# A change to a kernel

A Trainium2 kernel in raw Bass. Each change is traced through the code before it is run; then its result is given, and at the end why.

## The inputs

From the reference program:

~~~python
kernel_name = 'mk_gnn_preln_d4_gnn_r8_3beef2'
~~~

The reference program's inputs, by name, type and shape:

~~~text
x: float32 [6250, 64]
src: int32 [200000]
dst: int32 [200000]
edge_attr_16: float32 [200000, 16]
edge_attr_64: float32 [200000, 64]
L0_gnn_W_l: float32 [64, 64]
L0_gnn_b_l: float32 [64]
L0_gnn_W_r: float32 [64, 64]
L0_gnn_b_r: float32 [64]
L0_gnn_W_e: float32 [16, 64]
L0_gnn_att: float32 [4, 16]
L0_gnn_bias: float32 [64]
L0_gnn_gamma: float32 [64]
L0_gnn_beta: float32 [64]
L1_gnn_W1: float32 [64, 64]
L1_gnn_W2: float32 [64, 64]
L1_gnn_W3: float32 [64, 64]
L1_gnn_W4: float32 [64, 1]
L2_gnn_M_W: float32 [64, 128]
L2_gnn_M_b: float32 [64]
L2_gnn_U_W: float32 [64, 128]
L2_gnn_U_b: float32 [64]
L3_gnn_W: float32 [64, 64]
L3_gnn_b: float32 [64]
~~~

## The kernel

This version passes the check below. Parts that the changes do not touch are left out, as marked.

~~~python
from contextlib import ExitStack
import concourse.bass as bass
from concourse import mybir
F32 = mybir.dt.float32
BF16 = mybir.dt.bfloat16
I32 = mybir.dt.int32
F16 = mybir.dt.float16
ALU = mybir.AluOpType
ACT = mybir.ActivationFunctionType
AX_X = mybir.AxisListType.X
P = 128
D = 64
N = 6250
NT = (N + P - 1) // P
NP = NT * P
E = 200000
HEADS, C = 4, 16
G = 8
NCH = 1568
# ... lines 20 to 36 stand in the diff
NQ = GB // GQ
NBT = NCH // GB
W0 = D + HEADS + 1
APART = 2.0 ** 100
ZW = 1056
ZB = 14
ZR = (EP + NP) * D // (P * ZW * ZB)
BN_EPS = 1e-5
OUTSIDE = 1.0e6
ROUND = 1.5 * 2.0 ** 23
PT7 = 7
PIECE = NT // PT7
class Names:
    pass
class InOrder:
    def __init__(self, eng, sem, base=0):
        self.eng, self.sem, self.base, self.n = eng, sem, base, 0
    def __call__(self, ins):
        self.n += 1
        ins.then_inc(self.sem, 1)
        self.eng.wait_ge(self.sem, self.base + self.n)
def repeat(eng, n, turn):
    turn(0)
    with eng.Fori(1, n) as i:
        turn(i)
def wait_reuse(eng, sem, value):
    if not (isinstance(value, int) and value == 0):
        eng.wait_ge(sem, value)
class Stage:
    def __init__(self, nc, name):
        self.nc, self.name, self.ctx, self.sems = nc, name, ExitStack(), []
    def __enter__(self):
        return self
    def __exit__(self, *a):
        if self.sems and a[0] is None:
            with self.nc.Block() as block:
# ... lines 73 to 90 left out
def constants(nc, g, top):
    g.ident = top.sb("ident", [P, P])
# ... lines 93 to 99 left out
    with Stage(nc, "const") as st:
# ... lines 101 to 103 left out
        with st.block() as block:
            @block.gpsimd
            def _(pool):
                step = InOrder(pool, s_pool)
                step(pool.memset(g.ident[:, :], 0.0))
                step(pool.affine_select(out=g.ident[:, :], in_=g.ident[:, :], compare_op=ALU.not_equal, fill=1.0,
# ... lines 110 to 132 left out
        step = InOrder(dve, s_dve)
# ... lines 134 to 147 left out
def node_table(nc, g, name, src, w, width, bias_row, outs, norm=True, after=None):
    with Stage(nc, name) as st:
# ... lines 150 to 152 left out
        pt = [st.ps(f"pt{k}", [P, 512]) for k in range(2)]
        pw = [st.ps(f"pw{k}", [P, 512]) for k in range(2)]
        s_ln, s_act, s_h = st.sem("ln"), st.sem("act"), st.sem("h")
        s_w, s_one, s_t, s_tc, s_m, s_mc, s_o = (st.sem(k) for k in ("w", "one", "t", "tc", "m", "mc", "o"))
# ... lines 157 to 163 left out
        with st.block() as block:
# ... lines 165 to 178 left out
            def _(pe):
                for n, r in enumerate(tg):
                    if n >= 2:
                        pe.wait_ge(s_tc, n - 1)
                    for k, t in enumerate(r):
                        mm = nc.tensor.transpose(pt[n % 2][0:D, k * P:(k + 1) * P], src[:, t, :], g.ident[:, :])
                    mm.then_inc(s_t, 1)
                K = D if bias_row is None else D + 1
                pe.wait_ge(s_w, 16 if bias_row is None else 32)
                pe.wait_ge(s_one, 1)
                pe.wait_ge(s_tc, len(tg))
                for n, r in enumerate(wg):
                    if n >= 2:
                        pe.wait_ge(s_mc, n - 1)
                    for k, t in enumerate(r):
                        mm = nc.tensor.matmul(pw[n % 2][:, k * width:(k + 1) * width], hT[0:K, t * P:(t + 1) * P],
                                              ws[0:K, :], start=True, stop=True)
                    mm.then_inc(s_m, 1)
            @block.vector
            def _(dve):
                for n, r in enumerate(tg):
                    dve.wait_ge(s_t, n + 1)
                    nc.vector.tensor_copy(hT[0:D, r[0] * P:(r[-1] + 1) * P], pt[n % 2][0:D, 0:len(r) * P])\
                        .then_inc(s_tc, 1)
# ... lines 203 to 209 left out
def segment_ends(nc, g, top):
# ... lines 211 to 215 left out
    with Stage(nc, "ends") as st:
        last_i = st.sb("last_i", [P, NCH], I32)
# ... lines 218 to 227 left out
        with st.block() as block:
            @block.sync
            def _(sp):
                sp.dma_start(last_i[:, :], g.d["last"].partition_broadcast(P)).then_inc(s_l, 16)
                sp.wait_ge(s_l, 16)
            @block.vector
            def _(dve):
                step = InOrder(dve, s_d)
                dve.wait_ge(s_l, 16)
                step(nc.vector.tensor_copy(last[:, :], last_i[:, :]))
# ... lines 238 to 275 left out
def expand_rows(nc, g, st, res):
    TB = NCH // 14
# ... lines 278 to 293 left out
    with st.block() as block:
# ... lines 295 to 307 left out
        def _(dve):
# ... lines 309 to 320 left out
            step(v.tensor_scalar(src[:, :], src[:, :], 7, None, ALU.logical_shift_right))
# ... lines 322 to 335 left out
        def _(pe):
            def turn(i):
                for k in range(R):
                    pe.wait_ge(s_oh, i * (2 * R) + (2 * k + 2))
                    for j in range(J):
                        mm = nc.tensor.matmul(ph[:, 0:NT], ohl[k][:, j // 2, :, j % 2], ohr[k][:, j // 2, :, j % 2],
                                              start=isinstance(i, int) and i * R + k + j == 0, stop=False,
                                              skip_group_check=True)
                    mm.then_inc(s_hm, 1)
# ... lines 345 to 365 left out
def edge_loop(nc, g):
    R, GH = 2, GB * HEADS
    SL = R * NQ
    TURNS = NBT // R
    LAST = NBT - 1
    with Stage(nc, "att") as st:
# ... lines 372 to 376 left out
        acc = [[st.sb(f"acc{c}_{b}", [P, LO], BF16) for b in range(CR)] for c in range(CH)]
        msg = st.sb("msg", [P, GB, W0])
        with Stage(nc, "attc") as sc:
# ... lines 380 to 382 left out
            with sc.block() as block:
# ... lines 384 to 396 left out
                def _(dve):
                    nc.vector.memset(we[:, :], 0.0).then_inc(s_one, 1)
                    nc.vector.memset(msg[:, :, :], 1.0).then_inc(s_one, 1)
                    for c in range(CH):
                        nc.vector.memset(acc[c][CR - 1][:, :], 0.0).then_inc(s_one, 1)
# ... lines 402 to 412 left out
        S = [st.sb(f"S{s}", [P, GB, P]) for s in range(R)]
# ... lines 414 to 423 left out
        ohv = [[st.sb(f"ohv{c}_{h}", [P, CJ, P, 2], BF16) for h in range(2)] for c in range(CH)]
        ohl = [[st.sb(f"ohl{c}_{h}", [P, CJ // 2, LO, 2], BF16) for h in range(2)] for c in range(CH)]
        pl = [st.ps(f"pl{k}", [P, 512]) for k in range(2)]
        pt = st.ps("pt", [P, 512])
        pm = st.ps("pm", [P, 512])
        pc = [[st.ps(f"pc{c}_{b}", [P, 512]) for b in range(2)] for c in range(CH)]
        LT = pt[0:GH, 0:P]
        exb = xb[:, 0:GH].rearrange("p (h c) -> p c h", h=HEADS)
        topb = xb[:, GH:2 * GH].rearrange("p (h c) -> p c h", h=HEADS)
        s_step, s_go = st.sem("step"), st.sem("go")
# ... lines 434 to 441 left out
        s_oh, s_mm, s_acc = ([st.sem(f"{k}{c}") for c in range(CH)] for k in ("oh", "mm", "acc"))
        s_st = [[st.sem(f"st{c}_{b}") for b in range(CR)] for c in range(CH)]
        def known(n, under):
            return isinstance(n, int) and n < under
        with st.block() as block:
            @block.sync
            def _(sp):
                def turn(i):
                    for m in range(CB * CJ):
                        for c in range(CH):
                            row = sp.value_load(g.flush[0:1, bass.ds(i * (CB * CJ) + (c * CI + m), 1)])
                            sp.wait_ge(s_acc[c], i * (CB * CJ) + (m + 1))
                            sp.dma_start(g.A[bass.ds(row, P), :], acc[c][m % CR][:, :],
                                         bounds_check="skip_entire_dma").then_inc(s_st[c][m % CR], 16)
                turns(sp, TURNS, turn)
                for c in range(CH):
                    for b in range(CR):
                        sp.wait_ge(s_st[c][b], 16 * (CI // CR))
# ... lines 460 to 476 left out
            def _(pe):
                def item(i, t, c, m):
                    n = i * (CB * CJ) + (t * CJ + m)
                    h = t % 2
                    if m == 0:
                        pe.wait_ge(s_oh[c], i * (2 * CB) + (2 * t + 2))
# ... lines 483 to 487 left out
                    nc.tensor.matmul(pc[c][m % 2][:, 0:LO], ohv[c][h][:, m, :, 1], acc[c][(t * CJ + m - 1) % CR][:, :],
                                     start=False, stop=True).then_inc(s_mm[c], 1)
# ... lines 490 to 498 left out
                    pe.wait_ge(s_xe[k], i * (16 * R) + (16 * (t // NQ) + 16))
                def expand(t, j):
                    k = t % NQ
                    mm = nc.tensor.matmul(pl[k % 2][:, j * D:(j + 1) * D], S[t // NQ][:, k * GQ + j, :], xe[k][:, j, :],
                                          start=False, stop=j == GQ - 1, skip_group_check=True)
                    if j == GQ - 1:
                        mm.then_inc(s_pl, 1)
                def scores(b, s):
                    wait_reuse(pe, s_xb, b)
                    pe.wait_ge(s_L, b + 1)
                    nc.tensor.transpose(LT, L[s][:, :, :].rearrange("p h c -> p (h c)"), g.ident[:, :]).then_inc(s_LT, 1)
                def back(b):
                    pe.wait_ge(s_exp, b + 1)
                    nc.tensor.transpose(pt[:, P:P + GH], ex[:, :], g.ident[0:GH, 0:GH])
                    nc.tensor.transpose(pt[:, P + GH:P + 2 * GH], top_[:, :], g.ident[0:GH, 0:GH]).then_inc(s_back, 1)
                def sums(b, s, q, js):
                    n = b * NQ + q
                    if js[0] == 0:
                        wait_reuse(pe, s_ev, n)
                        pe.wait_ge(s_exm, b + 1)
                        pe.wait_ge(s_msg, n + 1)
                    for j in js:
                        mm = nc.tensor.matmul(pm[:, j * W0:(j + 1) * W0], S[s][:, q * GQ + j, :],
                                              msg[:, q * GQ + j, :], start=True, stop=True)
                    if js[-1] == GQ - 1:
                        mm.then_inc(s_sum, 1)
                def turn(i):
                    for t in range(SL):
                        s, k = divmod(t, NQ)
                        b = i * R + s
                        first, second = not known(b, 1), not known(b, 2)
                        if k == 1 and first:
                            scores(b - 1, 1 - s)
                        for m in range(CJ):
                            if t < CB:
                                for c in range(CH):
# ... lines 535 to 543 stand in the diff
                                sums(b - 1, 1 - s, m // 3, range(0, 4) if m % 3 == 0 else range(4, GQ))
                            if k < 2 and second and m in (0, 1):
                                sums(b - 2, s, 2 + k, range(0, 4) if m == 0 else range(4, GQ))
                turns(pe, TURNS, turn)
                for q in (2, 3):
                    sums(LAST - 1, (LAST - 1) % R, q, range(GQ))
                scores(LAST, LAST % R)
                back(LAST)
                for q in range(NQ):
                    sums(LAST, LAST % R, q, range(GQ))
            @block.vector
            def _(dve):
                v = nc.vector
                def same(i, t):
                    s, k = divmod(t, NQ)
                    n = i * SL + t
                    if not known(n, SL):
                        dve.wait_ge(s_sum, n + (1 - SL))
                    dve.wait_ge(s_dall[k], i * (16 * R) + (16 * s + 16))
                    v.tensor_tensor(S[s][:, k * GQ:(k + 1) * GQ, :], dall[k][:, :, :],
                                    spread(dst[:, bass.ds(i * (R * GB) + t * GQ, GQ)].unsqueeze(2), [P, GQ, P]),
                                    ALU.is_equal).then_inc(s_S, 1)
                def items(i, t, c):
                    h = t % 2
                    n0 = i * (CB * CJ) + (c * CI + t * CJ)
                    if not known(i, 1) or t >= 2:
                        dve.wait_ge(s_mm[c], i * (CB * CJ) + ((t - 1) * CJ if t >= 2 else -t * CJ))
                    v.tensor_tensor(ohv[c][h][:, :, :, :], spread(c_row2[:, :, :].unsqueeze(1), [P, CJ, P, 2]),
                                    spread(g.vals[:, bass.ds(n0, CJ), :].unsqueeze(2), [P, CJ, P, 2]), ALU.is_equal)\
                        .then_inc(s_oh[c], 1)
                    v.tensor_tensor(ohl[c][h][:, :, :, :], spread(c_lo2[:, :, :].unsqueeze(1), [P, CJ // 2, LO, 2]),
                                    spread(g.lo[:, bass.ds(n0, CJ)].rearrange("p (j two) -> p j two", two=2).unsqueeze(2),
                                           [P, CJ // 2, LO, 2]), ALU.is_equal).then_inc(s_oh[c], 1)
                def logits(i, n, b, s, k):
                    step = InOrder(dve, s_step, n * 3 + (b * 4 + (4 if k else 0)))
                    dve.wait_ge(s_pl, n + 1)
                    dve.wait_ge(s_gl[s][k], i * (16 * GQ) + 16 * GQ)
                    v.tensor_tensor(t1[:, :, :], pl[k % 2][:, 0:GQ * D].rearrange("p (c d) -> p c d", d=D),
                                    gl[s][:, k * GQ:(k + 1) * GQ, :], ALU.add).then_inc(s_t1, 1)
                    dve.wait_ge(s_t1, n + 1)
                    step(v.scalar_tensor_tensor(out=t2[:, :, :], in0=t1[:, :, :], scalar=0.2, in1=t1[:, :, :],
                                                op0=ALU.mult, op1=ALU.max))
                    step(v.tensor_tensor(t2[:, :, :], t2[:, :, :], spread(att[:, :].unsqueeze(1), [P, GQ, D]),
                                         ALU.mult))
                    step(v.tensor_reduce(L[s][:, :, k * GQ:(k + 1) * GQ].rearrange("p h g -> p g h"),
                                         t2[:, :, :].rearrange("p g (h c) -> p g h c", c=C), AX_X, ALU.add))
                    if k == NQ - 1:
                        dve.sem_inc(s_L, 1)
                def softmax(b, n):
                    step = InOrder(dve, s_step, n * 3 + (b * 4 + 4))
                    dve.wait_ge(s_ends, b * (16 * HEADS) + 16 * HEADS)
                    step(v.tensor_tensor(apart[:, :], ends[:, 0:P + 1], ends[:, 1:P + 2], ALU.subtract))
                    step(v.tensor_scalar(apart[:, :], apart[:, :], APART, None, ALU.mult))
                    dve.wait_ge(s_LT, b + 1)
                    wait_reuse(dve, s_exp, b)
                    step(v.tensor_tensor_scan(fw[:, :], apart[:, 0:P], LT, -BIG, ALU.add, ALU.max))
                    wait_reuse(dve, s_back, b)
                    step(v.tensor_tensor_scan(top_[:, ::-1], apart[:, 1:P + 1][:, ::-1], fw[:, ::-1], -BIG,
                                              ALU.add, ALU.max))
                    v.tensor_tensor(fw[:, :], LT, top_[:, :], ALU.subtract).then_inc(s_sub, 1)
                def messages(b, s):
                    wait_reuse(dve, s_sum, b * NQ)
                    dve.wait_ge(s_xb, b + 1)
                    for k in range(NQ):
                        v.tensor_tensor(
                            msg[:, k * GQ:(k + 1) * GQ, 0:D].rearrange("p g (h c) -> p g h c", c=C),
# ... lines 610 to 612 left out
                def turn(i):
                    for t in range(SL):
# ... lines 615 to 617 left out
                        if t < CB:
# ... lines 619 to 635 left out
            def _(act):
# ... lines 637 to 662 left out
                def by_edge(b, s, i):
# ... lines 664 to 669 left out
                    nc.scalar.activation(xb[:, :], pt[:, P:P + 2 * GH], ACT.Copy).then_inc(s_xb, 1)
# ... lines 671 to 673 left out
                def keep_sums(b, s, q):
                    act.wait_ge(s_sum, b * NQ + (q + 1))
                    nc.scalar.activation(o[s][:, q * GQ:(q + 1) * GQ, 0:W0],
                                         pm[:, 0:GQ * W0].rearrange("p (c w) -> p c w", w=W0), ACT.Copy).then_inc(s_ev, 1)
                    if q == NQ - 1:
                        act.wait_ge(s_ev, b * NQ + NQ)
                        act.wait_ge(s_top, b + 1)
                        act.dma_start(g.tot0[:, bass.ds(b * GB, GB), :], o[s][:, :, :]).then_inc(s_out[s], 16)
                def count(i, t, c, m):
                    n, times = t * CJ + m, CB * CJ // CR
                    wait_reuse(act, s_st[c][n % CR], i * (16 * times) + 16 * (n // CR))
                    act.wait_ge(s_mm[c], i * (CB * CJ) + (n + 1))
                    nc.scalar.activation(acc[c][n % CR][:, :], pc[c][m % 2][:, 0:LO], ACT.Copy).then_inc(s_acc[c], 1)
                def turn(i):
                    if known(i, 1):
                        load_index(0, 0, 0)
                        load_index(1, 1, 0)
                        load_ends(0)
                        for n in range(3):
                            load_dst(n, n)
                            load_group(n, n, 0, 0)
                    final = isinstance(i, int) and i == TURNS - 1
                    for t in range(SL):
                        s, k = divmod(t, NQ)
                        b = i * R + s
                        first, second = not known(b, 1), not known(b, 2)
                        if not (final and t + 3 >= SL):
                            load_dst(i * SL + (t + 3), (k + 3) % NQ)
                        if k == 2 and first:
                            weights(b - 1)
                        for m in range(CJ):
                            if t < CB:
                                for c in range(CH):
                                    count(i, t, c, m)
                            if m == 1 and not (final and t + 3 >= SL):
                                load_group(i * SL + (t + 3), (k + 3) % NQ, s, i)
                            if k == 2 and first and m == 2:
                                by_edge(b - 1, 1 - s, i + (s - 1))
                            if k == 2 and first and m == 3:
                                load_ends(b)
                            if k == 1 and m == 4 and first and not (final and s == 1):
                                load_index(b + 1, 1 - s, i * (16 * GQ) + (0 if s == 0 else 16 * GQ))
                            if k == 3 and first and m in (2, 5):
                                keep_sums(b - 1, 1 - s, m // 3)
                            if k < 2 and second and m == 3:
                                keep_sums(b - 2, s, 2 + k)
                turns(act, TURNS, turn)
                keep_sums(LAST - 1, 0, 2)
                keep_sums(LAST - 1, 0, 3)
                weights(LAST)
                by_edge(LAST, 1, TURNS - 1)
                for q in range(NQ):
                    keep_sums(LAST, 1, q)
                for s in range(R):
                    act.wait_ge(s_out[s], 16 * TURNS)
        old = st.sb("old", [P, LO], BF16)
        s_old, s_sm, s_join = (st.sem(k) for k in ("old", "sm", "join"))
        with st.block() as block:
            @block.sync
            def _(sp):
                row = sp.value_load(g.joinw[0:1, 0:1], min_val=0, max_val=(NW - 1) * P)
                sp.dma_start(old[:, :], g.A[bass.ds(row, P), :]).then_inc(s_old, 16)
                sp.wait_ge(s_sm, 1)
                sp.dma_start(g.A[bass.ds(row, P), :], old[:, :]).then_inc(s_join, 16)
                sp.wait_ge(s_join, 16)
            @block.vector
            def _(dve):
                dve.wait_ge(s_old, 16)
                nc.vector.scalar_tensor_tensor(out=old[:, :], in0=acc[0][CR - 1][:, :], scalar=g.joink[:, 0:1],
                                               in1=old[:, :], op0=ALU.mult, op1=ALU.add).then_inc(s_sm, 1)
def sum_chunks(nc, g, name, wb):
    with Stage(nc, name) as st:
        R, RB = 2, 4
        KB, TB = 4, 4
        blocks = [range(q, min(q + KB, NT)) for q in range(0, NT, KB)]
        NK = len(blocks)
        halves = (range(0, (NK + 1) // 2), range((NK + 1) // 2, NK))
        dst_i = st.sb("dst_i", [P, NCH], I32)
        dst = st.sb("dst", [P, NCH])
        wbs = st.sb("wbs", [D, D])
        eye = st.sb("eye", [P, P], BF16)
        ixs = [st.sb(f"ixs{s}", [P, G], I32) for s in range(RB)]
        dall = [st.sb(f"dall{s}", [P, G, P], I32) for s in range(RB)]
        ea = [st.sb(f"ea{s}", [D, G * P]) for s in range(RB)]
        S = [st.sb(f"S{s}", [P, G, P]) for s in range(RB)]
# ... lines 759 to 766 left out
        pt = [st.ps(f"pt{k}", [P, 512]) for k in range(TB)]
        s_c, s_k, s_one, s_go, s_tp, s_tv = (st.sem(k) for k in ("c", "k", "one", "go", "tp", "tv"))
        s_msg, s_mm, s_ev, s_a, s_st, s_mb, s_t1 = (
            [st.sem(f"{k}{s}") for s in range(R)] for k in ("msg", "mm", "ev", "a", "st", "mb", "t1"))
# ... lines 771 to 776 left out
        with st.block() as block:
# ... lines 778 to 784 left out
            def _(dve):
                nc.vector.tensor_copy(eye[:, :], g.ident[:, :]).then_inc(s_one, 1)
# ... lines 787 to 796 left out
        with st.block() as block:
# ... lines 798 to 816 left out
            def _(dve):
                def body(u, dt, b, n, h):
                    for s in range(R):
                        c0 = u * (R * G) + s * G
                        q = h * R + s
                        wait_earlier(dve, s_mm[s], u)
# ... lines 823 to 833 left out
            def _(pe):
                def body(u, dt, b, n, h):
                    for s in range(R):
                        wait_reuse(pe, s_t1[s], u)
                        pe.wait_ge(s_ea[h * R + s], dt * 16 + 16)
                        for j in range(G):
                            mm = nc.tensor.matmul(pb[s][:, j, :], ea[h * R + s][:, j * P:(j + 1) * P], wbs[:, :],
                                                  start=True, stop=True)
                        mm.then_inc(s_mb[s], 1)
                    if h == 0:
                        pe.wait_ge(s_a[b], n * 16 + 16)
                    for k in halves[h]:
# ... lines 846 to 848 left out
                        for m, q in enumerate(blocks[k]):
                            mm = nc.tensor.matmul(pt[k % TB][:, m * P:(m + 1) * P], a[b][:, q * P:(q + 1) * P],
                                                  eye[:, :], start=True, stop=True)
                        mm.then_inc(s_tp, 1)
                    for s in range(R):
# ... lines 854 to 856 left out
                        for j in range(G):
                            mm = nc.tensor.matmul(pm[s][:, j, :], S[h * R + s][:, j, :], msg[h * R + s][:, j, :],
                                                  start=True, stop=True)
                        mm.then_inc(s_mm[s], 1)
                steps(pe, body)
            @block.scalar
            def _(act):
                def body(u, dt, b, n, h):
                    if h == 0:
                        wait_reuse(act, s_st[b], n * 16)
                    for k in halves[h]:
                        r = blocks[k]
                        act.wait_ge(s_tp, dt * NK + (k + 1))
                        nc.scalar.activation(at[b][:, r[0]:r[-1] + 1, :],
                                             pt[k % TB][:, 0:len(r) * P].rearrange("p (m e) -> p m e", e=P), ACT.Copy)\
# ... lines 872 to 876 left out
                    for s in range(R):
                        wait_earlier(act, s_mm[s], u)
# ... lines 879 to 881 left out
                    for s in range(R):
# ... lines 883 to 885 left out
                        act.wait_ge(s_mm[s], u + 1)
# ... lines 887 to 910 left out
def combine_chunks(nc, g, name, W, U):
# ... lines 912 to 915 left out
    with Stage(nc, name) as st:
# ... lines 917 to 925 left out
        pt = [st.ps(f"pt{k}", [P, 512]) for k in range(2)]
        s_l, s_t, s_tc, s_d, s_o, s_z = (st.sem(k) for k in ("l", "t", "tc", "d", "o", "z"))
        s_g = st.gather_sem(g, "rows")
        s_m = st.sem("m")
        with st.block() as block:
# ... lines 931 to 938 left out
            def _(pe):
                pe.wait_ge(s_l, 16)
                for b in range(B):
                    if b >= 2:
                        pe.wait_ge(s_tc, b - 1)
                    nc.tensor.transpose(pt[b % 2][0:W, 0:BP], lrow[:, b, :], g.ident[0:BP, 0:BP]).then_inc(s_t, 1)
            @block.vector
            def _(dve):
                for b in range(B):
                    dve.wait_ge(s_t, b + 1)
                    nc.vector.tensor_copy(LT[:, b * BP:(b + 1) * BP], pt[b % 2][0:W, 0:BP]).then_inc(s_tc, 1)
# ... lines 950 to 953 left out
                dve.wait_ge(s_tc, B)
# ... lines 955 to 962 left out
        with st.block() as block:
            @block.tensor
            def _(pe):
                for b in range(B):
                    if b >= 2:
                        pe.wait_ge(s_tc, B + b - 1)
                    nc.tensor.transpose(pt[b % 2][0:BP, 0:W], CT[:, b * BP:(b + 1) * BP], g.ident[0:W, 0:W])\
                        .then_inc(s_t, 1)
            @block.vector
            def _(dve):
                for b in range(B):
                    dve.wait_ge(s_t, B + b + 1)
                    nc.vector.tensor_copy(crow[:, b, :], pt[b % 2][0:BP, 0:W]).then_inc(s_tc, 1)
            @block.sync
            def _(sp):
                sp.wait_ge(s_tc, 2 * B)
# ... lines 979 to 998 left out
def combine_softmax(nc, g, name, U):
# ... lines 1000 to 1003 left out
    with Stage(nc, name) as st:
# ... lines 1005 to 1020 left out
        pt = [st.ps(f"pt{k}", [P, 512]) for k in range(2)]
        s_l, s_t, s_tc, s_d, s_o, s_z, s_a = (st.sem(k) for k in ("l", "t", "tc", "d", "o", "z", "a"))
        s_g = st.gather_sem(g, "rows")
        s_m = st.sem("m")
        with st.block() as block:
# ... lines 1026 to 1033 left out
            def _(pe):
                pe.wait_ge(s_l, 16)
                for b in range(2 * B):
                    if b >= 2:
                        pe.wait_ge(s_tc, b - 1)
# ... lines 1039 to 1041 left out
                    nc.tensor.transpose(pt[b % 2][0:W, 0:BP], a, g.ident[0:BP, 0:BP]).then_inc(s_t, 1)
            @block.vector
            def _(dve):
# ... lines 1045 to 1053 left out
                for b in range(2 * B):
                    dve.wait_ge(s_t, b + 1)
                    to = LT if b < B else LM
                    v.tensor_copy(to[:, b % B * BP:(b % B + 1) * BP], pt[b % 2][0:W, 0:BP]).then_inc(s_tc, 1)
# ... lines 1058 to 1060 left out
                dve.wait_ge(s_tc, 2 * B)
# ... lines 1062 to 1083 left out
        with st.block() as block:
            @block.tensor
            def _(pe):
                for b in range(2 * B):
                    if b >= 2:
                        pe.wait_ge(s_tc, 2 * B + b - 1)
                    a = CT if b < B else CM
                    nc.tensor.transpose(pt[b % 2][0:BP, 0:W], a[:, b % B * BP:(b % B + 1) * BP], g.ident[0:W, 0:W])\
                        .then_inc(s_t, 1)
            @block.vector
            def _(dve):
                for b in range(2 * B):
                    dve.wait_ge(s_t, 2 * B + b + 1)
                    to, a = ((crow[:, b, 0:W], pt[b % 2][0:BP, 0:W]) if b < B else
                             (crow[:, b - B, W:WM], pt[b % 2][0:BP, D:D + HEADS]))
                    nc.vector.tensor_copy(to, a).then_inc(s_tc, 1)
            @block.sync
            def _(sp):
                sp.wait_ge(s_tc, 4 * B)
# ... lines 1103 to 1140 left out
def attention_update(nc, g, U):
    with Stage(nc, "bn") as st:
# ... lines 1143 to 1150 left out
        s_c, s_d, s_mm, s_a = (st.sem(k) for k in ("c", "d", "mm", "a"))
        full = [P, NT, D]
        vbc = spread(g.valid[:, :].unsqueeze(2), full)
        with st.block() as block:
# ... lines 1155 to 1160 left out
            def _(dve):
# ... lines 1162 to 1175 left out
                dve.wait_ge(s_mm, 1)
# ... lines 1177 to 1181 left out
                dve.wait_ge(s_mm, 2)
# ... lines 1183 to 1188 left out
                step(v.tensor_tensor(o[:, :, :], o[:, :, :], g.h[:, :, :], ALU.add))
                dve.wait_ge(s_a, 2)
                step(v.tensor_tensor(g.x[:, :, :], g.x[:, :, :], sq[:, :, :], ALU.add))
            @block.tensor
            def _(pe):
                pe.wait_ge(s_d, 6)
                nc.tensor.matmul(ps[:, 0:D], g.ones[:, :], part[:, :], start=True, stop=True).then_inc(s_mm, 1)
                pe.wait_ge(s_d, 11)
                nc.tensor.matmul(ps[:, D:2 * D], g.ones[:, :], part[:, :], start=True, stop=True).then_inc(s_mm, 1)
            @block.scalar
            def _(act):
                act.wait_ge(s_d, 12)
                nc.scalar.activation(var[:, :], var[:, :], ACT.Sqrt).then_inc(s_a, 1)
                act.wait_ge(s_d, 17)
                nc.scalar.activation(sq[:, :, :], o[:, :, :], ACT.Gelu).then_inc(s_a, 1)
def item_columns(nc, g, st0):
    g.vals = st0.sb("vals", [P, NI, 2], F16)
    g.lo = st0.sb("lo", [P, NI], F16)
    g.flush = st0.sb("flush", [1, NI], I32)
    g.joinw = st0.sb("joinw", [1, CH - 1], I32)
    g.joink = st0.sb("joink", [P, CH - 1])
    with Stage(nc, "items") as st:
        last_i = st.sb("last_i", [P, NCH], I32)
        ci = st.sb("ci", [P, NCH], I32)
        key = st.sb("key", [P, NCH])
        junk = st.sb("junk", [P, NCH])
        icol = st.sb("icol", [P, IT], I32)
        item = st.sb("item", [P, IT])
        chunk = st.sb("chunk", [P, IT])
        chunk_i = st.sb("chunk_i", [P, IT], I32)
        win = st.sb("win", [P, IT])
        dr = st.sb("dr", [P, IT, P + 2], I32)
        sr = st.sb("sr", [P, IT, P], I32)
        hi = st.sb("hi", [P, IT, P])
        rkr = st.sb("rkr", [P, IT, P])
# ... lines 1224 to 1229 stand in the diff
        s_g = st.gather_sem(g, "rows")
        s_go = st.sem("go")
        with st.block() as block:
            @block.sync
            def _(sp):
                sp.dma_start(last_i[:, :], g.d["last"].partition_broadcast(P)).then_inc(s_l, 16)
                sp.wait_ge(s_l, 16)
            @block.gpsimd
            def _(pool):
                nc.gpsimd.iota(ci[:, :], [[1, NCH]], base=0, channel_multiplier=0).then_inc(s_io, 1)
                nc.gpsimd.iota(icol[:, :], [[P, IT]], base=0, channel_multiplier=1).then_inc(s_io, 1)
                pool.wait_ge(s_go, 1)
                for t in range(IT):
                    at = bass.IndirectOffsetOnAxis(ap=chunk_i[:, t:t + 1], axis=0)
                    nc.gpsimd.indirect_dma_start(out=dr[:, t, :], out_offset=None, in_=g.d["dst_rows"], in_offset=at)\
                        .then_inc(s_g, 16)
                    nc.gpsimd.indirect_dma_start(out=sr[:, t, :], out_offset=None, in_=g.d["src_rows"], in_offset=at)\
                        .then_inc(s_g, 16)
                pool.wait_ge(s_g, 32 * IT)
            @block.vector
            def _(dve):
                v = nc.vector
# ... lines 1252 to 1258 stand in the diff
                    step(v.tensor_scalar(junk[:, :], key[:, :], item[:, t:t + 1], 0.0, ALU.is_lt, ALU.add,
                                         accum_out=chunk[:, t:t + 1]))
                step(v.tensor_copy(chunk_i[:, :], chunk[:, :]))
                step(v.tensor_tensor(win[:, :], item[:, :], chunk[:, :], ALU.subtract))
                step(v.memset(end[:, 0:1], -1.0))
                step(v.memset(end[:, 1:2], OUTSIDE))
                dve.sem_inc(s_go, 1)
        with st.block() as block:
            @block.sync
            def _(sp):
                with nc.allow_non_contiguous_dma(reason="one value per item"):
                    sp.dma_start(g.scr_win[1:IT * P + 1].rearrange("(t p) -> p t", p=P), win[:, :]).then_inc(s_w, 16)
                    sp.dma_start(g.scr_win[0:1].unsqueeze(0), end[:, 0:1]).then_inc(s_w, 16)
                    sp.dma_start(g.scr_win[IT * P + 1:IT * P + 2].unsqueeze(0), end[:, 1:2]).then_inc(s_w, 16)
                sp.wait_ge(s_w, 48)
                sp.dma_start(cur[:, :], g.scr_win[1:IT * P + 1].partition_broadcast(P)).then_inc(s_b, 16)
                sp.dma_start(near[:, :], g.scr_win[0:IT * P].partition_broadcast(P)).then_inc(s_b, 16)
                sp.wait_ge(s_b, 32)
                sp.wait_ge(s_e, 1)
                sp.dma_start(near[:, :], g.scr_win[2:IT * P + 2].partition_broadcast(P)).then_inc(s_b, 16)
                sp.wait_ge(s_b, 48)
            @block.vector
            def _(dve):
                v = nc.vector
                step = InOrder(dve, s_d, IT + 7)
                step(v.tensor_copy(lor[:, :, :], sr[:, :, :]))
                step(v.tensor_scalar(hi[:, :, :], lor[:, :, :], -(LO - 1) / 2.0, 1.0 / LO, ALU.add, ALU.mult))
                step(v.tensor_scalar(hi[:, :, :], hi[:, :, :], ROUND, None, ALU.add))
                step(v.tensor_scalar(hi[:, :, :], hi[:, :, :], -ROUND, None, ALU.add))
                step(v.scalar_tensor_tensor(out=lor[:, :, :], in0=hi[:, :, :], scalar=-float(LO), in1=lor[:, :, :],
                                            op0=ALU.mult, op1=ALU.add))
                step(v.scalar_tensor_tensor(out=rkr[:, :, :], in0=dr[:, :, 2:P + 2], scalar=float(HI), in1=hi[:, :, :],
                                            op0=ALU.mult, op1=ALU.add))
                step(v.scalar_tensor_tensor(out=rkr[:, :, :], in0=spread(win[:, :].unsqueeze(2), [P, IT, P]),
                                            scalar=-float(P), in1=rkr[:, :, :], op0=ALU.mult, op1=ALU.add))
                step(v.tensor_scalar(rkr[:, :, :], rkr[:, :, :], -1.0, 255.0, ALU.max, ALU.min))
# ... lines 1295 to 1303 stand in the diff
                    step(v.tensor_copy(g.joink[:, c - 1:c], near[:, c * CI:c * CI + 1]))
                    step(v.memset(near[:, c * CI:c * CI + 1], 0.0))
                    step(v.tensor_scalar(g.joinw[:, c - 1:c], cur[0:1, c * CI:c * CI + 1], float(P), None, ALU.mult))
                step(v.tensor_scalar(near[:, :], near[:, :], g.dcol1[:, :], -1.0, ALU.mult, ALU.add))
                step(v.tensor_copy(g.vals[:, :, 1], near[:, 0:NI]))
                dve.sem_inc(s_e, 1)
                dve.wait_ge(s_b, 48)
                step(v.tensor_tensor(near[0:1, :], cur[0:1, :], near[0:1, :], ALU.not_equal))
                step(v.tensor_scalar(cur[0:1, :], cur[0:1, :], -float(NW), None, ALU.add))
                step(v.tensor_tensor(cur[0:1, :], cur[0:1, :], near[0:1, :], ALU.mult))
                step(v.tensor_scalar(g.flush[:, :], cur[0:1, 0:NI], float(NW), float(P), ALU.add, ALU.mult))
            @block.tensor
            def _(pe):
# ... lines 1317 to 1326 stand in the diff
    step(v.tensor_copy(parts[0], x))
    step(v.tensor_tensor(r, x, parts[0], ALU.subtract))
    step(v.tensor_copy(parts[1], r))
    step(v.tensor_tensor(r, r, parts[1], ALU.subtract))
    step(v.tensor_copy(parts[2], r))
def layer1(nc, g):
    PASSES, GR = 3, NT // PIECE
    CW = PIECE * P
    with Stage(nc, "l1") as st:
        base = st.sb("base", [P, NT, D])
        a = [st.sb(f"a{c}", [P, PIECE, CW], BF16) for c in range(GR)]
        s_in, s_used = ([st.sem(f"{k}{c}") for c in range(GR)] for k in ("in", "used"))
        Acols = g.A[0:NP * HI, :].rearrange("(n h) l -> n (h l)", h=HI).rearrange("(t p) k -> p t k", p=P)
        with Stage(nc, "l1n") as sn:
            s_ln, s_act, s_h = sn.sem("ln"), sn.sem("act"), sn.sem("h")
            with sn.block() as block:
                layernorm_relu(nc, g, sn, block, s_ln, s_act, s_h)
                @block.sync
                def _(sp):
                    for c in range(GR):
                        sp.dma_start(a[c][:, :, :], Acols[:, c * PIECE:(c + 1) * PIECE, 0:CW]).then_inc(s_in[c], 16)
        node_product(nc, g, "l1b", [g.h], g.d["L1_W1T"], base)
        with Stage(nc, "l1v") as sn:
            w4 = sn.sb("w4", [D, 1])
            w3 = sn.sb("w3", [D, D])
            vrow = sn.sb("vrow", [P, D])
            outer = sn.sb("outer", [P, NT, D])
            pv = sn.ps("pv", [P, 512])
            s_c, s_d, s_m = sn.sem("c"), sn.sem("d"), sn.sem("m")
            full = [P, NT, D]
            with sn.block() as block:
                @block.sync
                def _(sp):
                    with nc.allow_non_contiguous_dma(reason="a column of 64"):
                        sp.dma_start(w4[:, :], g.d["L1_W4"]).then_inc(s_c, 16)
                    sp.dma_start(w3[:, :], g.d["L1_W3T"]).then_inc(s_c, 16)
# ... lines 1363 to 1383 left out
        s_c, s_d, s_sm, s_t, s_tc, s_nm, s_add, s_go = (st.sem(k) for k in
# ... lines 1385 to 1395 left out
        with st.block() as block:
# ... lines 1397 to 1411 left out
            def _(pe):
                def transposes(n, k):
                    pe.wait_ge(s_sm, n + 1)
                    pe.sem_inc(s_go, 1)
                    for q in range(PIECE):
                        mm = nc.tensor.transpose(pn[k][q // 4][0:D, q % 4 * P:(q % 4 + 1) * P], sm[:, q, :],
                                                 g.ident[:, :])
                    mm.then_inc(s_t, 1)
                def products(n, k):
                    pe.wait_ge(s_tc, n + 1)
                    for q in range(PIECE):
                        mm = nc.tensor.matmul(pn[k][2][:, q * D:(q + 1) * D], sT[:, q * P:(q + 1) * P], w2[:, :],
                                              start=True, stop=True)
                    mm.then_inc(s_nm, 1)
                pe.wait_ge(s_c, 16)
                for p in range(PASSES):
                    def body(n, k, first):
                        if not known(n, 2):
                            pe.wait_ge(s_add, n - 1)
                        for c in range(GR):
                            pe.wait_ge(s_in[c], n * 16 + 16)
                            if first:
                                pe.wait_ge(s_d, MORE * p + STEP * (c + 1))
                            for t in range(PIECE):
                                for q in range(PIECE):
                                    mm = nc.tensor.matmul(pn[k][q // 2][:, q % 2 * 3 * D:(q % 2 + 1) * 3 * D],
# ... lines 1438 to 1440 left out
                            mm.then_inc(s_used[c], 1)
# ... lines 1442 to 1449 left out
            def _(dve):
# ... lines 1451 to 1455 left out
                for p in range(PASSES):
                    def body(n, k, first):
# ... lines 1458 to 1464 left out
                        dve.wait_ge(s_t, n + 1)
                        v.tensor_copy(sT[:, 0:4 * P], pn[k][0][0:D, 0:4 * P])
                        v.tensor_copy(sT[:, 4 * P:CW], pn[k][1][0:D, 0:3 * P]).then_inc(s_tc, 1)
# ... lines 1468 to 1480 left out
def node_product(nc, g, name, srcs, w, out, post=None):
    K = D * len(srcs)
    with Stage(nc, name) as st:
        ws = st.sb("ws", [K, D])
        sT = st.sb("sT", [K, NP])
        pt = [st.ps(f"pt{k}", [P, 512]) for k in range(2)]
        pw = [st.ps(f"pw{k}", [P, 512]) for k in range(2)]
        s_w, s_t, s_tc, s_m, s_mc, s_j, s_jc = (st.sem(k) for k in ("w", "t", "tc", "m", "mc", "j", "jc"))
# ... lines 1489 to 1498 left out
        with st.block() as block:
# ... lines 1500 to 1504 left out
            def _(pe):
                for n, r in enumerate(tg):
                    if n >= 2:
                        pe.wait_ge(s_tc, n - 1)
                    for k, t in enumerate(r):
                        mm = nc.tensor.transpose(pt[n % 2][0:K, k * P:(k + 1) * P], joined[:, t, :], g.ident[:, :])
                    mm.then_inc(s_t, 1)
                pe.wait_ge(s_w, 16)
                pe.wait_ge(s_tc, len(tg))
                for n, r in enumerate(wg):
                    if n >= 2:
                        pe.wait_ge(s_mc, n - 1)
                    for k, t in enumerate(r):
                        mm = nc.tensor.matmul(pw[n % 2][:, k * D:(k + 1) * D], sT[:, t * P:(t + 1) * P], ws[:, :],
                                              start=True, stop=True)
                    mm.then_inc(s_m, 1)
            @block.vector
            def _(dve):
                for n, r in enumerate(tg):
                    dve.wait_ge(s_t, n + 1)
                    nc.vector.tensor_copy(sT[:, r[0] * P:(r[-1] + 1) * P], pt[n % 2][0:K, 0:len(r) * P])\
                        .then_inc(s_tc, 1)
# ... lines 1527 to 1566 left out
def hops(nc, g, y):
    R, TURNS = PIECE, NT // PIECE
    HOPS = 2
    with Stage(nc, "l3") as st:
        dis = st.sb("dis", [P, NT, 1])
        at = [st.sb(f"at{s}", [P, NP], BF16) for s in range(R)]
        s_in, s_mm = ([st.sem(f"{k}{s}") for s in range(R)] for k in ("in", "mm"))
# ... lines 1574 to 1597 left out
        with st.block() as block:
# ... lines 1599 to 1603 left out
            def _(sp):
                for hop in range(HOPS):
                    done = hop * TURNS
                    def turn(i):
                        for s in range(R):
                            sp.wait_ge(s_mm[s], i + (done + 1))
# ... lines 1610 to 1612 left out
                    if hop == 0:
                        for s in range(R):
                            sp.wait_ge(s_mm[s], TURNS)
                            sp.dma_start(at[s][:, :], g.AT[s * P:(s + 1) * P, :]).then_inc(s_in[s], 16)
            @block.tensor
            def _(pe):
                for hop in range(HOPS):
                    done = hop * TURNS
                    def body(i, s, dt):
                        wait_reuse(pe, s_y[s], i + done)
                        pe.wait_ge(s_in[s], (i + done) * 16 + 16)
                        for q in range(NT):
                            if isinstance(dt, int) and dt == 0 and q % PIECE == 0:
                                pe.wait_ge(s_d, ready(hop, q // PIECE))
                            mm = nc.tensor.matmul(pn[s][:, 0:3 * D], at[s][:, q * P:(q + 1) * P], E3[hop][:, q, :],
                                                  start=(q == 0), stop=(q == NT - 1))
                        mm.then_inc(s_mm[s], 1)
                    tiles(pe, body)
            @block.vector
            def _(dve):
# ... lines 1633 to 1640 left out
                for hop in range(HOPS):
                    done = hop * TURNS
                    def turn(i):
                        for s in range(R):
                            dve.wait_ge(s_mm[s], i + (done + 1))
# ... lines 1646 to 1657 left out
def scratch(nc, g):
# ... lines 1659 to 1666 left out
    g.scr_win = dram("scr_win", [IT * P + 2])
# ... lines 1668 to 1779 left out
~~~

## The check

Each version is built for the chip and then run in the instruction-level simulator with its race detector on. The run must end, and the outputs must be finite and agree with the reference within bounds. A version can fail by a data race, a semaphore race, a deadlock, NaN or inf, wrong values, a read of memory that it has not written, or a refusal by the build. The simulator fills memory that was never written with NaN and refuses most reads of bytes that still belong to an earlier tile.

## Change 1, to the kernel above

~~~diff
--- before.py
+++ after.py
@@ -20,17 +20,17 @@
 EP = NCH * P
 NG = NCH // G
 PAD = NP - 1
-WIN = 8
+WIN = 4
 HI = P // WIN
 LO = NP // HI
 NW = NP // WIN
 ITEMS = NCH + NW - 1
 IT = (ITEMS + P - 1) // P
 CH = 2
-CI = 1176
-CJ = 6
+CI = 1568
+CJ = 8
 CB = 7
-CR = 7
+CR = 8
 NI = CH * CI
 BIG = 3.0e38
 GB, GQ = 28, 7
@@ -535,9 +535,8 @@
                                     item(i, t, c, m)
                             if m == 0:
                                 attributes(i, t)
-                            expand(t, m)
-                            if m == CJ - 1:
-                                expand(t, GQ - 1)
+                            if m < GQ:
+                                expand(t, m)
                             if k == 2 and m == 1 and first:
                                 back(b - 1)
                             if k == 3 and first and m in (0, 1, 3, 4):
@@ -1224,6 +1223,7 @@
         lor = st.sb("lor", [P, IT, P])
         cur, near = (st.sb(k, [P, IT * P]) for k in ("cur", "near"))
         end = st.sb("end", [1, 2])
+        NB = len(range(0, IT, 4))
         pt = [st.ps(f"pt{k}", [P, 4, P]) for k in range(2)]
         s_l, s_d, s_io, s_t, s_tc, s_w, s_b, s_e = (st.sem(k) for k in
                                                     ("l", "d", "io", "t", "tc", "w", "b", "e"))
@@ -1252,7 +1252,7 @@
                 step = InOrder(dve, s_d)
                 dve.wait_ge(s_l, 16)
                 dve.wait_ge(s_io, 2)
-                step(v.tensor_scalar(last_i[:, :], last_i[:, :], 3, None, ALU.logical_shift_right))
+                step(v.tensor_scalar(last_i[:, :], last_i[:, :], 2, None, ALU.logical_shift_right))
                 step(v.tensor_tensor(key[:, :], last_i[:, :], ci[:, :], ALU.add))
                 step(v.tensor_copy(item[:, :], icol[:, :]))
                 for t in range(IT):
@@ -1295,9 +1295,9 @@
                 for k, to in enumerate((g.vals[:, :, 0], g.lo[:, :])):
                     for n, r in enumerate(range(0, IT, 4)):
                         m = min(4 * P, NI - r * P)
-                        dve.wait_ge(s_t, k * 5 + n + 1)
+                        dve.wait_ge(s_t, k * NB + n + 1)
                         v.tensor_copy(to[:, r * P:r * P + m],
-                                      pt[(k * 5 + n) % 2][:, :, :].rearrange("p k e -> p (k e)")[:, 0:m]).then_inc(s_tc, 1)
+                                      pt[(k * NB + n) % 2][:, :, :].rearrange("p k e -> p (k e)")[:, 0:m]).then_inc(s_tc, 1)
                 dve.wait_ge(s_b, 32)
                 step(v.tensor_tensor(near[:, :], cur[:, :], near[:, :], ALU.is_equal))
                 for c in range(1, CH):
@@ -1317,10 +1317,10 @@
                 for k, a in enumerate((rkr, lor)):
                     pe.wait_ge(s_d, IT + 7 + 8)
                     for n, r in enumerate(range(0, IT, 4)):
-                        if k * 5 + n >= 2:
-                            pe.wait_ge(s_tc, k * 5 + n - 1)
+                        if k * NB + n >= 2:
+                            pe.wait_ge(s_tc, k * NB + n - 1)
                         for q in range(min(4, IT - r)):
-                            mm = nc.tensor.transpose(pt[(k * 5 + n) % 2][:, q, :], a[:, r + q, :], g.ident[:, :])
+                            mm = nc.tensor.transpose(pt[(k * NB + n) % 2][:, q, :], a[:, r + q, :], g.ident[:, :])
                         mm.then_inc(s_t, 1)
 def split3(dve, step, x, parts, r):
     v = dve
~~~

### Trace

**1. The diff, hunk by hunk.**
- Constants: `WIN` 8→4, `CI` 1176→1568, `CJ` 6→8, `CR` 7→8. Derived: `HI` 16→32, `LO` 392→196, `NW` 784→1568, `ITEMS` 2351→3135, `IT` 19→25, `NI` 2352→3136. Touched: `acc`, `ohv`, `ohl`, `g.vals`, `g.lo`, `g.flush`, `g.A` rows, `s_st`, `s_mm`, `s_acc`.
- PE turn: `expand(t, m)` under `if m < GQ`, and the doubled last call goes.
- `item_columns`: `NB = len(range(0, IT, 4))` is defined.
- The shift of `last_i` goes from 3 to 2.
- DVE copies out of `pt`: 5→`NB` in the wait and the slot.
- PE transposes into `pt`: 5→`NB` in wait and slot.

**2. Geometry.** HI·LO = 32·196 = 6272 = NP, so `Acols`, which folds `(n h) l -> n (h l)`, still has rows of NP. A window is 4 nodes × 32 rows = 128 = P. NW·P = 200704 = NP·HI. Items: 1568 + 1567 = 3135 ≤ NI = 3136 ≤ IT·P = 3200. Per turn CB·CJ = 56, and 28 turns give 1568 = CI. The shift by 2 divides by WIN = 4. These agree.

**3. Item numbering.** `key` = (last>>2) + ci, at most 1567 + 1567 = 3134. Does an item past the end read a new chunk index? Items 3135..3199 count all 1568 keys, so `chunk` = 1568. The old items 2351..2431 reached that same 1568, so the gather's largest row index is unchanged. The sizes of `dst_rows` are left out. All counts stay below 2^24.

**4. Row keys.** `hi` = round((x − 97.5)/196): with x = h·196 + l the fraction lies in ±0.4975, so rounding gives h. `rkr` = dr·32 + hi − 128·win: for dr in [4w, 4w+3] it is 0..127. Outside it is below 0 or at least 128, and clipping to −1..255 maps none into 0..127. dr·32 is about 200704, exact in fp32. In F16, 255 and `lo` ≤ 195 are exact. Could the dummy item 3135 (win 1567, chunk 1568) add counts? It is the twin of old item 2351 (win 783); a padding node at NP would give 200704 − 200576 = 128, outside the rows. The contents of that row are left out.

**5. InOrder counts.** The first block makes 3 + IT + 4 = IT + 7 = 32 steps, matching base `IT + 7`. The PE waits for `IT + 7 + 8` = 40, which is the clip, the eighth step of the second block, so both `rkr` and `lor` are complete.

**6. Transposes.** range(0,25,4) has 7 entries, so NB = 7; range(0,19,4) had 5. Use index u = k·7 + n, 0..13.
- u = 0, 1: no reuse wait. u = 2 waits `s_tc` ≥ 1, the copy of u = 0, in slot 0.
- u = 7 (k = 1, n = 0) waits ≥ 6, copy of u = 5, slot 1. u = 13 waits ≥ 12, copy of u = 11, slot 1.
- DVE waits `s_t` ≥ u + 1 and reads slot u%2.

The last group has r = 24: one transpose writes 128 columns, and m = min(512, 3136 − 3072) = 64 are copied. At r = 20, m = 512 with four transposes. Every `g.vals[:, :, 0]` and `g.lo` column 0..3135 is written, and `pt` remains one 2 KiB bank.

**7. Windows and flush.** `cur` and `near` have 3200 columns, fed by `scr_win` of IT·P + 2 = 3202. Flush is window·128 where the next window differs, else 1568·128 = 200704, one window past the last legal start, which `bounds_check="skip_entire_dma"` drops. The allocation of `g.A` is left out. The join takes item c·CI = 1568, sets its carry to 0 and keeps `joink`. `joinw` is at most 1567·128 = `(NW - 1) * P`.

**8. The acc ring.** Is per-turn m % CR still the global slot? 56 % 8 = 0, so yes.
- First item: carry `acc[c][(0 - 1) % 8]` = slot 7, zeroed through `acc[c][CR - 1]`.
- Turn 1, n = 0: carry slot 7, written by turn 0's n = 55 (55 % 8 = 7).
- Last: 55 % 8 = 7, which is what the join reads.
- `count` has times = 56//8 = 7. i = 0, n = 8 waits `s_st` ≥ 16; i = 1, n = 0 waits 112 = 7·16, all the slot's stores of turn 0; i = 27, n = 55 waits 27·112 + 96 = 3120, leaving only its own store. SP's final wait 16·196 = 3136 equals 28·7·16.

Each slot has its own semaphore and the act wait keeps one store in flight, so the Trainium skill's DMA warning about two transfers filling one count does not arise. `m % 2` for `pc` alternates across t because 8 is even. The guard lines of `item` (483–487) are left out.

**9. One-hot reuse.** DVE at t ≥ 2 waits `s_mm` ≥ i·56 + (t−1)·8, which covers all items of t−2, the last user of half h. At t = 0, i ≥ 1 it waits i·56: t = 6, half 0, is done. At t = 1 it waits i·56 − 8: t = 5, half 1, ended at 48. `ds(n0, 8)` ends at 1568 + 1568 = 3136 at most. The `ohl` pairing needs CJ even; it is.

**10. The expand move.** m = 0..7, so `expand` runs for j = 0..6 once each, `stop` and `s_pl` at j = 6, m = 6. `attributes` still precedes at m = 0. Can the later `s_pl` close a cycle? PE item m = 6 now stands before it and needs act's earlier counts. Between count 5 and count 6 act may run `keep_sums(b - 1, 1 - s, 1)` at m = 5, whose `s_sum` comes from PE sums at m = 3, 4, already issued and needing only `s_msg`. Those sums preceded the old last expand as well. `by_edge` at m = 2 needs `back` at m = 1, earlier on PE. The DVE work for `s_oh` of t is needed at m = 0, ahead of either position. No new edge points backwards. Sums at m in (0,1,3,4) and keeps at 2, 5, 3 all exist with CJ = 8; `pm` is guarded by `s_ev`.

**11. PSUM and operands.** `pc` uses 196 fp32 columns, within one bank. The bank count is unchanged. Matmul operands have the same form with fewer columns.

**12. Space.** Edge stage: acc 10976→6272, ohv 12288→16384, ohl 18816→12544, and vals/lo/flush +3136 +1568 +3136. Net is +960 bytes before any shrink of `c_lo2`. `item_columns` rises from about 117 KB to about 146 KB of visible tensors per partition; with `g.x` and `g.h` that is about 171 KB against about 208 KiB. The rest of the resident set is left out, so the total cannot be formed. Other stages living beside `g.vals` grow by 7840 bytes. `s_st` adds two semaphores.

**13. Weighing.** No printed line fails. The riskiest new access is the ring `acc[c][n % CR]` with eight slots, closed by `wait_reuse(act, s_st[c][n % CR], i * (16 * times) + 16 * (n // CR))` with 56 divisible by 8. Next is the moved last `expand`, closed by `if m < GQ` covering j = 0..6. The remaining doubt is SBUF space and unseen lines. The forecast is a pass.

Verdict before the run: it passes the check (chance of passing: 82 in 100).

### Result

The version passed the check. It also gave the right result on a Trainium2 chip.

## Why change 1 passed

A near version deadlocked:

~~~text
DeadlockException: Deadlock detected!
simulate(): machine quiescent with 5 timeline(s) still parked — deadlock:
  Core 0: PE waits for DVE, DVE waits for PE.
  The program has branches, so an instruction said to be still to come may never run.
  Core 0: PE is stuck at I-23296 (FusedRegOps, just before kernel.py:485): att_oh0 (Sem184) is 16 and must be >= 30. DVE I-7349 (TensorTensor, kernel.py:570) would add 1, but comes 1 instruction after I-23303, where DVE is stuck; 31 more instructions would add to it.
[cut]
~~~

From that version to this one (the hunks that bear on the fault; 2 others are left out):

~~~diff
--- before.py
+++ after.py
@@ -29,7 +29,7 @@
 CH = 2
 CI = 1568
-CJ = 4
-CB = 14
-CR = 14
+CJ = 8
+CB = 7
+CR = 8
 NI = CH * CI
 BIG = 3.0e38
@@ -567,5 +567,5 @@
                     n0 = i * (CB * CJ) + (c * CI + t * CJ)
                     if not known(i, 1) or t >= 2:
-                        dve.wait_ge(s_mm[c], i * (CB * CJ) + (t - 1) * CJ)
+                        dve.wait_ge(s_mm[c], i * (CB * CJ) + ((t - 1) * CJ if t >= 2 else -t * CJ))
                     v.tensor_tensor(ohv[c][h][:, :, :, :], spread(c_row2[:, :, :].unsqueeze(1), [P, CJ, P, 2]),
                                     spread(g.vals[:, bass.ds(n0, CJ), :].unsqueeze(2), [P, CJ, P, 2]), ALU.is_equal)\
~~~

The place most easily broken is the split of 56 items per chain and turn. Every count assumes `CB * CJ` items per turn, but the turns run `for t in range(SL)` with `SL = R * NQ` = 8, and only blocks with `t < CB` happen. `CB` must therefore not exceed 8.

This version reaches 56 by raising `CJ` to 8 and keeping `CB = 7`: blocks 0 to 6 all run, and 28 turns give 1568 = `CI`.

The near version took `CB = 14`, `CJ = 4`. Its product is also 56, yet only 8 blocks run, giving 8·2 = 16 increments of `s_oh` and 32 items. In turn 1 PE waits for `i * (2 * CB) + (2 * t + 2)` = 28 + 2 = 30. The message prints exactly 16 and 30.

DVE's own wait is not named. It is likely the one on `s_mm[c]` in `items`, asking for 56 − 4 = 52 where 32 is reachable.

The rule comes from the code and the message's numbers. Here the same wait asks 14 + 2 = 16 at turn 1, after 14 increments from turn 0. The odd `CB` makes t = 0 reuse the half of t = 6, hence `-t * CJ`, which asks for all 56.

The trace in hindsight. The forecast was right. One clause of step 10 is false: the sums do not need "only `s_msg`". When `js[0] == 0`, `sums` also waits for `s_ev` and `s_exm`. Those sums stood before the last `expand` in the old order too, so the step's conclusion stands. Steps 8 and 9 did most of the work: the ring of eight slots with 56 % 8 = 0, and the one-hot waits of 56 and 48 at turn 1. Both recount correctly, as do step 6's fourteen groups of transposes and step 12's net 960 bytes.

One gap remains: step 2 states "Per turn CB·CJ = 56" without setting `CB` against `SL` = 8, the inequality that the near version broke.

The pass settles step 12's open space total and step 7's unseen size of `g.A` for this build. Step 3 left the sizes of `dst_rows` open, step 4 the row contents and step 8 the guard in `item`; no fault showed there on the tested input.

To carry over. When a fixed number of items per turn is split anew into blocks, check that the block count fits the loop that issues the blocks (`CB` against `SL`), besides checking that the product is unchanged.
